# Regrouping the GpSimd set-up of the routing-table constants by start partition, with completion waits between the groups

A Trainium2 kernel in raw Bass, reviewed for correctness before it was run.

## The reference

~~~python
import numpy as np
import jax
import jax.numpy as jnp
def _softmax(x, axis=-1):
    return jax.nn.softmax(x, axis=axis)
def _gelu(x):
    return jax.nn.gelu(x, approximate=True)
def _silu(x):
    return jax.nn.silu(x)
def _sigmoid(x):
    return jax.nn.sigmoid(x)
def _layernorm(x, axis=-1, eps=1e-05):
    m = jnp.mean(x, axis=axis, keepdims=True)
    v = jnp.var(x, axis=axis, keepdims=True)
    return (x - m) / jnp.sqrt(v + eps)
def _scatter_add(tgt, idx, src, axis=0):
    return tgt.at[idx].add(src)
def _segment_sum(src, seg, n):
    return jax.ops.segment_sum(src, seg, n)
kernel_name = 'mk_adj_ffn_d1_adj_r2_d3022d'
def setup_inputs(seed: int=0):
    np.random.seed(seed)
    _w = jnp.asarray
    def _rec_inputs():
        import jax
        import jax.numpy as jnp
        _gk = jax.random.key(seed)
        x = -0.0005207 + 1.001 * jax.random.normal(jax.random.fold_in(_gk, 1), (2048, 128), jnp.float32)
        _w = (1.0 + jnp.arange(2048, dtype=jnp.float32)) ** (-0.5)
        _w = _w / _w.mean()
        _pij = jnp.clip(0.00195312 * _w[:, None] * _w[None, :], 0.0, 1.0)
        _a = jax.random.uniform(jax.random.fold_in(_gk, 2), (2048, 2048)) < _pij
        adj = _a.astype(jnp.int32)
        return (x, adj)
    x, adj = _rec_inputs()
    def _L0_gnn_setup():
        import jax, jax.numpy as jnp
        import numpy as np
        N = 4096
        D_IN = 128
        D_OUT = 128
        NEG_INF = -9000000000000000.0
        key = jax.random.key(seed)
        k1, k2, k3, k4 = jax.random.split(key, 4)
        node_features = jax.random.normal(k1, (N, D_IN), dtype=jnp.float32)
        adjacency_matrix = jax.random.randint(k2, (N, N), 0, 2, dtype=jnp.int32)
        W = jax.random.normal(k3, (D_OUT, D_IN), dtype=jnp.float32) / np.sqrt(D_IN)
        b_W = jnp.zeros((D_OUT,), dtype=jnp.float32)
        a_vec = jax.random.normal(k4, (2 * D_OUT,), dtype=jnp.float32) / np.sqrt(2 * D_OUT)
        b_a = jnp.zeros((1,), dtype=jnp.float32)
        return {'node_features': node_features, 'adjacency_matrix': adjacency_matrix, 'W': W, 'b_W': b_W, 'a_vec': a_vec, 'b_a': b_a}
    _L0_gnn_all = _L0_gnn_setup()
    _L0_gnn_in = {k: v for k, v in _L0_gnn_all.items() if k in ('W', 'b_W', 'a_vec', 'b_a')}
    del _L0_gnn_all
    def _L0_ffn_setup():
        import jax, jax.numpy as jnp
        import numpy as np
        D_IN, D_HID, D_OUT = (128, 256, 128)
        N_EXPERTS, TOP_K = (64, 2)
        B, S = (8, 2048)
        key = jax.random.key(seed)
        ks = jax.random.split(key, 8)
        scale_in = 1.0 / np.sqrt(D_IN)
        scale_hid = 1.0 / np.sqrt(D_HID)
        return {'x': jax.random.normal(ks[0], (B, S, D_IN), dtype=jnp.float32), 'Wr': jax.random.uniform(ks[1], (D_IN, N_EXPERTS), jnp.float32, -scale_in, scale_in), 'br': jax.random.uniform(ks[2], (N_EXPERTS,), jnp.float32, -scale_in, scale_in), 'W1': jax.random.uniform(ks[3], (N_EXPERTS, D_IN, D_HID), jnp.float32, -scale_in, scale_in), 'b1': jax.random.uniform(ks[4], (N_EXPERTS, D_HID), jnp.float32, -scale_in, scale_in), 'W2': jax.random.uniform(ks[5], (N_EXPERTS, D_HID, D_OUT), jnp.float32, -scale_hid, scale_hid), 'b2': jax.random.uniform(ks[6], (N_EXPERTS, D_OUT), jnp.float32, -scale_hid, scale_hid)}
    _L0_ffn_all = _L0_ffn_setup()
    _L0_ffn_in = {k: v for k, v in _L0_ffn_all.items() if k in ('Wr', 'br', 'W1', 'b1', 'W2', 'b2')}
    del _L0_ffn_all
    return {'x': x, 'adj': adj, 'L0_gnn_W': _L0_gnn_in['W'], 'L0_gnn_b_W': _L0_gnn_in['b_W'], 'L0_gnn_a_vec': _L0_gnn_in['a_vec'], 'L0_gnn_b_a': _L0_gnn_in['b_a'], 'L0_ffn_Wr': _L0_ffn_in['Wr'], 'L0_ffn_br': _L0_ffn_in['br'], 'L0_ffn_W1': _L0_ffn_in['W1'], 'L0_ffn_b1': _L0_ffn_in['b1'], 'L0_ffn_W2': _L0_ffn_in['W2'], 'L0_ffn_b2': _L0_ffn_in['b2']}
def reference(x, adj, L0_gnn_W, L0_gnn_b_W, L0_gnn_a_vec, L0_gnn_b_a, L0_ffn_Wr, L0_ffn_br, L0_ffn_W1, L0_ffn_b1, L0_ffn_W2, L0_ffn_b2):
    import jax
    import jax.numpy as jnp
    def _L0_gnn_ref(node_features, adjacency_matrix, W, b_W, a_vec, b_a):
        import jax, jax.numpy as jnp
        import numpy as np
        N = 4096
        D_IN = 128
        D_OUT = 128
        NEG_INF = -9000000000000000.0
        h = node_features @ W.T + b_W
        a1, a2 = (a_vec[:D_OUT], a_vec[D_OUT:])
        e = (h @ a1)[:, None] + (h @ a2)[None, :] + b_a[0]
        e = jnp.where(e > 0, e, 0.2 * e)
        scores = jnp.where(adjacency_matrix > 0, e, jnp.float32(NEG_INF))
        attention = jax.nn.softmax(scores, axis=1)
        h_prime = attention @ h
        return h_prime
    def _L0_ffn_ref(x, Wr, br, W1, b1, W2, b2):
        import jax, jax.numpy as jnp
        import numpy as np
        D_IN, D_HID, D_OUT = (128, 256, 128)
        N_EXPERTS, TOP_K = (64, 2)
        B, S = (8, 2048)
        Bx, Sx, D = x.shape
        xf = x.reshape(-1, D)
        T = xf.shape[0]
        E = Wr.shape[1]
        logits = xf @ Wr + br
        topk_logits, topk_idx = jax.lax.top_k(logits, TOP_K)
        gates = jax.nn.softmax(topk_logits, axis=1)
        combine = jnp.zeros((T, E), xf.dtype).at[jnp.arange(T)[:, None], topk_idx].add(gates)
        out = jnp.zeros((T, W2.shape[-1]), xf.dtype)
        for e in range(E):
            h = jax.nn.relu(xf @ W1[e] + b1[e])
            y = h @ W2[e] + b2[e]
            out = out + combine[:, e:e + 1] * y
        return out.reshape(Bx, Sx, -1)
    x = x + _L0_gnn_ref(_layernorm(x, axis=-1), adj, L0_gnn_W, L0_gnn_b_W, L0_gnn_a_vec, L0_gnn_b_a)
    x = x + _L0_ffn_ref(_layernorm(x, axis=-1)[None], L0_ffn_Wr, L0_ffn_br, L0_ffn_W1, L0_ffn_b1, L0_ffn_W2, L0_ffn_b2)[0]
    return x
_drawn_inputs = setup_inputs
def setup_inputs(seed=0):
    import zlib
    import numpy as np
    out = dict(_drawn_inputs(seed))
    spreads = {'L0_gnn_b_W': (0.0, 0.1)}
    factors = {'L0_ffn_b1': 4.594}
    for name, (base, spread) in spreads.items():
        noise = np.random.default_rng([zlib.crc32(name.encode()), seed]).standard_normal(out[name].shape)
        drawn = base * np.exp(spread * noise) if base else spread * noise
        out[name] = jnp.asarray(drawn.astype(out[name].dtype))
    for name, factor in factors.items():
        out[name] = (out[name] * factor).astype(out[name].dtype)
    return out
~~~

## The kernel before

This version failed with a data race:

~~~text
RaceCondition: Serialization hazard (Pool instruction with Q7 core 0 writing SBUF partitions 64-79 then Pool instruction with Q7 core 4 writing SBUF partitions 64-79): the earlier instruction is Pool instruction #51 and engine Pool is only synchronized with Pool instructions through #25 when the current instruction issues; two Q7 cores both reading, or both writing, the same 16 SBUF partitions at the same time can corrupt data and hang the Pool engine (seen on trn2 hardware). Make the Pool engine wait for the earlier instruction's completion before it issues the current one.
Earlier instruction:
I-167 :  PL TensorCopy out=[dt.float32@r_blk_set+6144:[[96, 1], [1, 96]]] in=[dt.float32@iota_p_set+8192:[[128, 1], [1, 96]]] 
Current instruction:
I-171 :  PL Iota out=[dt.int32@steps_i_set+128:[[160, 128], [1, 32]]] pattern=[[128, 32]] base=0 channel_multiplier=1  update:S[s_pl]++1
~~~

Parts that the change does not touch are left out, as marked.

~~~python
from contextlib import ExitStack
import concourse.bass as bass
from concourse import mybir
def build(nc, x, adj, weights, biases, w1, b1, w2, b2, out):
    F32, BF16, I32, U32 = mybir.dt.float32, mybir.dt.bfloat16, mybir.dt.int32, mybir.dt.uint32
    ALU, ACT = mybir.AluOpType, mybir.ActivationFunctionType
    AX = mybir.AxisListType
    P = 128
    N, D = x.shape
    T = N // P
    E = b2.shape[0]
    HID = w2.shape[2] * P
    HB = HID // P
    TOPK = 2
    GRP = 4
    START = [0, 4, 8, 11, 14, T]
    NG = len(START) - 1
    SIZE = [START[q + 1] - START[q] for q in range(NG)]
    SLOT = [0, GRP, 0, 3, 6]
    COUNTED = 3
    TURNED = [7, 11, 14, T, T + 2]
    CHOSEN = [9, 13, 15, T + 1, T + 3]
    CB = 4
    ROW = D + 2
    ID_COL, GATE_COL = D, D + 1
    NB = TOPK * N // P
    PAIRS = NB + E - 1
    UH, UY, UG = 4, 2, 8
    UW, RING, LATE = 4, 48, 4
    PACK = 4
    WORDS = -(-PAIRS // PACK)
    TAB = PACK * WORDS
    assert TOPK * E == P and TAB <= P and NB <= 32 and E <= 64
    EPS = 1e-5
    SLOPE = 0.2
    PENALTY = 2.0 ** 53
    HIGHEST = 3.0e38
    MAGIC = 1.5 * 2.0 ** 23
    ROUND = (P - 1) / (2.0 * P)
    ctx = ExitStack()
    with ctx:
        def sb(name, shape, dt=F32):
            return ctx.enter_context(nc.sbuf_tensor(name, shape, dt))
        def sem(name):
            return ctx.enter_context(nc.semaphore(name))
        table = nc.dram_tensor("table", (E * N, ROW), I32, kind="Internal").ap()
        result = nc.dram_tensor("result", (TOPK * N, D), F32, kind="Internal").ap()
        HEAD = 8
# ... lines 49 to 63 left out
        carve = carver([0])
        w1_all = carve(RING * HID)
        w1s = w1_all.rearrange("p (e h) -> p e h", e=RING)
        combT = w1_all[:, 0:N]
        w1u = carve(UW * HID).rearrange("p (u h) -> p u h", u=UW)
        y_all = carve(NB * D).rearrange("p (b d) -> p b d", b=NB)
        xT_all = carve(NB * P)
        hT = carve(UH * HB * P).rearrange("p (u b i) -> p u b i", u=UH, b=HB)
        b1p = carve(HB * TAB).rearrange("p (b i) -> p b i", b=HB)
        words = carve(2 * WORDS).bitcast(I32).rearrange("p (k i) -> p k i", k=2)[0:1, :, :]
        above, mask = (carve(TAB) for _ in range(2))
        w_later, w_here, w_done = (carve(NB)[0:E, :] for _ in range(3))
        in_block = carve(P)[0:E, :]
        gidx = carve(NB).bitcast(I32)
        rtab = carve(NB).bitcast(I32)[0:1, :]
        comb = carve(T * TOPK * E).rearrange("p (t k e) -> p t k e", t=T, k=TOPK)
        zl = xT_all.rearrange("p (k t d) -> p k t d", k=TOPK, t=T)
        xh, xhT = z_r[:, 1, :].rearrange("p (t d) -> p t d", t=T), z_r[:, 2, :]
        s8 = sb("s8", [P, T])
        xs = sb("xs", [P, T, D])
        w2s = sb("w2s", [P, RING, HB, D])
        rows_out = sb("rows_out", [P, T, TOPK, ROW])
        rows_in = rows_out[:, :, :, :].rearrange("p t k w -> p (t k) w")
# ... lines 87 to 91 left out
        ones = sb("ones", [P, P], BF16)
        iota_p = sb("iota_p", [P, P])
        iota_i = sb("iota_i", [P, P], I32)
        iota_e, iota_b = iota_p[:, 0:E], iota_p[:, 0:NB]
        ones_f = sb("ones_f", [E, P])
        before_f = sb("before_f", [E + 1, E])
        upto_f = sb("upto_f", [E + 1, E])
        steps_i = sb("steps_i", [P, TAB + 2 * NB], I32)
        steps = sb("steps", [P, TAB + 2 * NB])
        pair_of, block_at, slot_at = steps[0:E, 0:TAB], steps[0:E, TAB:TAB + NB], steps[:, TAB + NB:TAB + 2 * NB]
        part = sb("part", [E, P])
        side = sb("side", [E + 1, P])
        wide = sb("wide", [E, P])
        radix = sb("radix", [E + 1, 2 * PACK])
        turn_e = sb("turn_e", [E, 1])
        edge = sb("edge", [E + 1, 1])
        mark = sb("mark", [E, 2])
        frac = sb("frac", [E, 1])
        num = sb("num", [E, 3])
        r_lo, r_hi, r_blk = (sb(f"r_{k}", [E + 1, TAB]) for k in ("lo", "hi", "blk"))
        r_slot, r_hot = (sb(f"r_{k}", [E, TAB]) for k in ("slot", "hot"))
        b1_s = sb("b1_s", [E, HID])
        pidx_i = sb("pidx_i", [P, 1], I32)
# ... lines 115 to 150 left out
        bank = [ctx.enter_context(nc.psum_tensor(f"bank{i}", [P, 512], F32)) for i in range(8)]
# ... lines 152 to 155 left out
        d_w2 = sem("d_w2")
        d_late1 = [sem(f"d_late1_{i}") for i in range((E - RING) // LATE)]
        d_late2 = [sem(f"d_late2_{i}") for i in range((E - RING) // LATE)]
        d_adj = [sem(f"d_adj{i}") for i in range(4)]
        d_put = sem("d_put")
# ... lines 161 to 221 left out
        s_zero = sem("s_zero")
        s_tri = sem("s_tri")
        e_g = [sem(f"e_g{i}") for i in range(UG)]
        e_w = sem("e_w")
# ... lines 226 to 250 left out
        def load_words(engine, name, k, i0, i1):
            regs = [engine.alloc_register(f"{name}{i}") for i in range(i0, i1)]
            engine.load(regs, words[0:1, k, i0:i1])
            return [engine.snap(r, min_val=0, max_val=(32, 64)[k] ** PACK - 1) for r in regs]
        def block_of(engine, regs, p):
            return engine.snap(regs[p // PACK] // 32 ** (p % PACK) % 32, min_val=0, max_val=NB - 1)
        def slot_of(engine, regs, p):
            return nc.s_assert_within(regs[p // PACK] // 64 ** (p % PACK) % 64, 0, RING - 1,
                                      skip_runtime_bounds_check_because="slots are below RING by construction")
        @block.sync
        def _(sp):
            xt = x.rearrange("(t p) d -> p t d", p=P)
            for c in range(4):
                sp.dma_start(xs[:, 4 * c:4 * c + 4, :], xt[:, 4 * c:4 * c + 4, :]).then_inc(d_x[c], 16)
            for t in range(8, T):
                sp.wait_ge(s_lk, t - 3)
                e0, ne = (t - 8) * (RING // 8), RING // 8
                sp.dma_start(w2s[:, e0:e0 + ne, :, :], w2[:, e0:e0 + ne, :, :]).then_inc(d_w2, 16)
            for c in range(RING // HEAD):
                if c == 1:
                    sp.wait_ge(s_z, T)
                if c == RING // HEAD - 1:
                    sp.wait_ge(s_lk, T - 1)
                e0 = c * HEAD
                sp.dma_start(w1s[:, e0:e0 + HEAD, :], w1[:, e0:e0 + HEAD, :]).then_inc(d_w1, 16)
            for c in range((E - RING) // LATE):
                e0, u0 = RING + c * LATE, c * LATE
                done = NB + u0 + LATE - 1
                sp.wait_ge(e_w, done)
                sp.dma_start(w1s[:, u0:u0 + LATE, :], w1[:, e0:e0 + LATE, :]).then_inc(d_late1[c], 16)
                sp.wait_ge(e_y, done)
                sp.dma_start(w2s[:, u0:u0 + LATE, :, :], w2[:, e0:e0 + LATE, :, :]).then_inc(d_late2[c], 16)
            sp.wait_ge(e_put, 16 * NB)
            zt = result.rearrange("(k p t) d -> p k t d", k=TOPK, p=P)
            for c in range(4):
                sp.dma_start(zl[:, :, 4 * c:4 * c + 4, :], zt[:, :, 4 * c:4 * c + 4, :]).then_inc(d_z[c], 16)
            ot = out.rearrange("(t p) d -> p t d", p=P)
            for c in range(4):
                sp.wait_ge(s_f2, c + 1)
                sp.dma_start(ot[:, 4 * c:4 * c + 4, :], xs[:, 4 * c:4 * c + 4, :]).then_inc(d_out, 16)
            sp.wait_ge(d_out, 64)
        @block.gpsimd
        def _(pool):
            def link(ins, n=[0]):
                n[0] += 1
                ins.then_inc(s_pl, 1)
                pool.wait_ge(s_pl, n[0])
            def load(t):
                if t >= 4:
                    pool.wait_ge(s_pen, t - 3)
                pool.dma_start(adj_r[:, t % 4, :], adj[t * P:(t + 1) * P, :]).then_inc(d_adj[t % 4], 16)
            pool.memset(expo[:, :], -0.5)
            link(pool.memset(ident[:, :], 0.0))
            pool.affine_select(out=ident[:, :], in_=ident[:, :], compare_op=ALU.not_equal, fill=1.0,
                               base=0, pattern=[[-1, P]], channel_multiplier=1).then_inc(s_const, 1)
            pool.memset(h[:, :, D + 1:D + 2], 1.0).then_inc(s_pool, 1)
            link(pool.memset(ones[:, :], 1.0))
            pool.affine_select(out=before[:, :], in_=ones[:, :], compare_op=ALU.is_gt, fill=0.0,
                               base=0, pattern=[[1, P]], channel_multiplier=-1).then_inc(s_pool, 1)
            pool.affine_select(out=upto[:, :], in_=ones[:, :], compare_op=ALU.is_ge, fill=0.0,
                               base=0, pattern=[[1, P]], channel_multiplier=-1).then_inc(s_pool, 1)
            pool.iota(iota_i[:, :], pattern=[[1, P]], base=0, channel_multiplier=0)
            pool.iota(ids[:, :, :], pattern=[[1, T], [N, TOPK]], base=0, channel_multiplier=T)
            link(pool.iota(pidx_i[:, :], pattern=[[1, 1]], base=0, channel_multiplier=1))
            pool.tensor_copy(iota_p[:, :], iota_i[:, :])
            pool.tensor_copy(pidx[:, :], pidx_i[:, :])
            pool.memset(cnt[:, 0, :], 0.0).then_inc(s_pool, 1)
            for c in range(4):
                pool.wait_ge(s_stat, c + 1)
                ct = slice(4 * c, 4 * c + 4)
                pool.tensor_tensor(rstd[:, ct], ve[:, ct], expo[:, ct], ALU.pow).then_inc(s_rstd, 1)
                load(c)
            def rstd_of(t):
                pool.wait_ge(s_mv2, t + 1)
                pool.tensor_scalar(ve2[:, t:t + 1], mv2[:, t, 1:2], EPS, None, ALU.add).then_inc(s_ve2, 1)
                pool.wait_ge(s_ve2, t + 1)
                pool.tensor_tensor(rstd2[:, t:t + 1], ve2[:, t:t + 1], expo[:, 0:1], ALU.pow).then_inc(s_rstd2, 1)
                pool.wait_ge(s_rstd2, t + 1)
                pool.tensor_scalar(nm2[:, t:t + 1], mv2[:, t, 0:1], rstd2[:, t:t + 1], -1.0, ALU.mult, ALU.mult).then_inc(s_nm2, 1)
            def counts(q):
                pool.wait_ge(s_both, q + 1)
                b = both[:, kept(q), :]
                acc = cnt[:, q, :]
                for g in range(SIZE[q] - 1):
                    link(pool.tensor_tensor(cnt_t[:, g % 2, :], acc, b[:, g, :], ALU.add))
                    acc = cnt_t[:, g % 2, :]
                pool.tensor_tensor(cnt[:, q + 1, :], acc, b[:, SIZE[q] - 1, :], ALU.add).then_inc(s_cnt, 1)
            def place(q, t):
                pool.wait_ge(s_pos, q + 1)
                for k in range(TOPK):
                    pool.indirect_dma_start(table[:, :], bass.IndirectOffsetOnAxis(pos[:, t, k:k + 1], 0),
                                            rows_out[:, t, k, :].bitcast(I32), None).then_inc(d_put, 16)
            load(4)
            pool.memset(ones_f[:, :], 1.0)
            pool.tensor_copy(before_f[0:E, :], before[0:E, 0:E])
            pool.memset(before_f[E:E + 1, :], 1.0)
            pool.tensor_copy(upto_f[0:E, :], upto[0:E, 0:E])
            pool.memset(upto_f[E:E + 1, :], 1.0)
            pool.memset(edge[E:E + 1, :], -ROUND)
            pool.memset(side[0:E, :], 1.0)
            pool.memset(side[E:E + 1, :], -float(P))
            pool.memset(wide[:, :], float(P))
            for j in range(PACK):
                pool.memset(radix[0:E, j:j + 1], -(32.0 ** j))
                pool.memset(radix[E:E + 1, j:j + 1], 32.0 ** j)
                pool.memset(radix[0:E, PACK + j:PACK + j + 1], 64.0 ** j)
            for into in (r_lo, r_hi, r_blk):
                pool.tensor_copy(into[E:E + 1, :], iota_p[E:E + 1, 0:TAB])
            pool.tensor_scalar(part[:, :], iota_p[0:E, :], -1.0 / P, ROUND, ALU.mult, ALU.add)
            pool.iota(steps_i[0:E, 0:TAB], pattern=[[1, TAB]], base=int(MAGIC), channel_multiplier=-1)
            pool.iota(steps_i[0:E, TAB:TAB + NB], pattern=[[1, NB]], base=int(MAGIC), channel_multiplier=0)
            link(pool.iota(steps_i[:, TAB + NB:TAB + 2 * NB], pattern=[[P, NB]], base=0, channel_multiplier=1))
            pool.tensor_copy(steps[0:E, 0:TAB + NB], steps_i[0:E, 0:TAB + NB])
            pool.tensor_copy(slot_at, steps_i[:, TAB + NB:TAB + 2 * NB])
            link(pool.memset(turn_e[:, :], 1.0))
            pool.affine_select(out=turn_e[:, :], in_=turn_e[:, :], compare_op=ALU.not_equal, fill=1.0 - RING,
                               base=1 - RING, pattern=[[1, 1]], channel_multiplier=1).then_inc(s_tri, 1)
            for s in range(T + 5):
                if 0 <= s - 3 < T:
                    rstd_of(s - 3)
                if s + 5 < T:
                    load(s + 5)
                for q in range(NG):
                    if s == CHOSEN[q] and q < COUNTED:
                        counts(q)
                    for j in range(SIZE[q]):
                        if s == CHOSEN[q] + 1 + (j if q == 0 else j // 2 if q == 1 else 0):
                            place(q, START[q] + j)
            pool.wait_ge(s_gidx, 1)
            pool.wait_ge(d_put, 16 * TOPK * T)
            for b in range(NB):
                if b >= UG:
                    pool.wait_ge(e_g[b % UG], 16 * (b // UG))
                pool.indirect_dma_start(rows_in[:, b, :].bitcast(I32), None, table[:, :],
                                        bass.IndirectOffsetOnAxis(gidx[:, b:b + 1], 0)).then_inc(e_g[b % UG], 16)
            pool.wait_ge(s_tab, 1)
            for b in range(NB):
                pairs_through = pool.value_load(rtab[:, b:b + 1], min_val=1, max_val=PAIRS)
                pool.wait_ge(e_acc, pairs_through)
                pool.nop(nofuse=True)
                pool.tensor_scalar(y_all[:, b, :], y_all[:, b, :], rows_in[:, b, GATE_COL:GATE_COL + 1], None, ALU.mult).then_inc(e_gated, 1)
                pool.wait_ge(e_gated, b + 1)
                pool.indirect_dma_start(result[:, :], bass.IndirectOffsetOnAxis(rows_in[:, b, ID_COL:ID_COL + 1].bitcast(I32), 0),
                                        y_all[:, b, :], None).then_inc(e_put, 16)
        @block.scalar
        def _(act):
            act.dma_start(wts[:, :], weights).then_inc(d_small, 16)
            act.dma_start(bss[:, :], biases.to_broadcast([P, D + 1 + E])).then_inc(d_small, 16)
            for k in range(TOPK):
                act.dma_start(b2_s[k * E:(k + 1) * E, :], b2).then_inc(d_small, 16)
            act.dma_start(b1_s[:, :], b1).then_inc(d_small, 16)
            for b in range(4):
                act.wait_ge(s_xT, b + 1)
                act.activation(xhT[:, 512 * b:512 * b + 512], bank[b][:, :], ACT.Copy).then_inc(s_xTs, 1)
            for b in range(4):
                act.wait_ge(s_tr, b + 1)
                act.activation(trow[:, 512 * b:512 * b + 512], bank[b][:, :], ACT.Copy, scale=-1.0).then_inc(s_trs, 1)
            def scores(t):
                if t == 0:
                    act.wait_ge(s_s8, 1)
                act.wait_ge(s_z, t + 1)
                act.activation(r8[:, t:t + 1], tneg[:, t:t + 1], ACT.Relu, bias=s8[:, t:t + 1], scale=SLOPE - 1.0).then_inc(s_rv, 1)
                act.wait_ge(s_rv, t + 1)
                act.activation(c_lo[:, t:t + 1], tneg[:, t:t + 1], ACT.Identity, bias=r8[:, t:t + 1], scale=-SLOPE).then_inc(s_lo, 1)
                act.wait_ge(s_lo, t + 1)
                act.activation(low(t), z_r[:, t % 3, :], ACT.Identity, bias=c_lo[:, t:t + 1], scale=SLOPE).then_inc(s_low, 1)
            def evac(t):
                for b in range(4):
                    act.wait_ge(s_pt, 4 * t + b + 1)
                    if t >= 2:
                        act.wait_ge(s_o, t - 1)
                    act.activation(pt_r[:, t % 2, CB * b:CB * b + CB, :].rearrange("p c i -> p (c i)"),
                                   bank[b][:, :], ACT.Exp, scale=-1.0).then_inc(s_ea, 1)
            def norm(t):
                act.wait_ge(s_nm2, t + 1)
                act.activation(rows_out[:, t, :, 0:D],
                               xs[:, t, :].rearrange("p (k d) -> p k d", k=1).to_broadcast([P, TOPK, D]),
                               ACT.Identity, bias=nm2[:, t:t + 1], scale=rstd2[:, t:t + 1]).then_inc(s_row, 1)
            def route_a(q):
                act.wait_ge(s_x2t, q + 1)
                n = SIZE[q] * P
                act.activation(x2T[:, 0:n], M0[:, 0:n], ACT.Copy).then_inc(s_x2s, 1)
            def route_b(q):
                n = SIZE[q]
                act.wait_ge(s_gd, q + 1)
                act.activation(ge[:, 0:n], gd[:, 0:n], ACT.Exp).then_inc(s_ge, 1)
            for s in range(T + 4):
                if s < T:
                    scores(s)
                if 4 <= s <= T:
                    norm(s - 4)
                if 1 <= s <= T:
                    evac(s - 1)
                if T <= s < T + 3:
                    norm(s - 3)
                for q in range(NG):
                    if s == TURNED[q]:
                        route_a(q)
                    if s == CHOSEN[q]:
                        route_b(q)
            for k in range(2):
                act.activation(y_all[:, 16 * k:16 * k + 16, :],
                               ident[:, :].rearrange("p (b d) -> p b d", b=1).to_broadcast([P, 16, D]), ACT.Copy, scale=0.0).then_inc(s_zero, 1)
            act.wait_ge(s_tp, 6)
            act.activation(b1p[:, :, :], bank[5][:, 0:HB * TAB].rearrange("p (b i) -> p b i", b=HB), ACT.Copy).then_inc(s_b1, 1)
            def x_evac(b):
                act.wait_ge(e_xt, b + 1)
                act.activation(xT_all[:, P * b:P * b + P], xp(b), ACT.Copy).then_inc(e_xts, 1)
            def relu(p):
                act.wait_ge(e_h, p + 1)
                act.activation(hT[:, p % UH, 0, :], hp(p, 0), ACT.Relu, bias=b1p[:, 0, p:p + 1]).then_inc(e_ha, 1)
            def fetch(p):
                if RING <= p < E and (p - RING) % LATE == 0:
                    act.wait_ge(d_late1[(p - RING) // LATE], 16)
                if p >= UW:
                    act.wait_ge(e_h, p - UW + 1)
                u = slot_of(act, slots, p)
                act.activation(w1u[:, p % UW, :], w1s[:, bass.ds(u, 1), :].rearrange("p e h -> p (e h)"), ACT.Copy).then_inc(e_w, 1)
            act.wait_ge(d_w1, 16 * (RING // HEAD))
            act.wait_ge(s_tab, 1)
            slots = load_words(act, "act_u", 1, 0, WORDS)
# ... lines 472 to 476 left out
            for p in range(PAIRS):
                relu(p)
                if p + 2 < NB:
                    x_evac(p + 2)
                if p + UW - 1 < PAIRS:
# ... lines 482 to 486 left out
        def _(dve):
            chain = [0]
            def link(ins):
                chain[0] += 1
                ins.then_inc(s_dve, 1)
                dve.wait_ge(s_dve, chain[0])
            def stats(c):
                dve.wait_ge(d_x[c], 16)
                for t in range(4 * c, 4 * c + 4):
                    ins = dve.bn_stats(st[:, t, :], xs[:, t, :])
                link(ins)
                for t in range(4 * c, 4 * c + 4):
                    ins = dve.bn_aggr(mv[:, t, :], st[:, t, :])
                link(ins)
                dve.tensor_scalar(ve[:, 4 * c:4 * c + 4], mv[:, 4 * c:4 * c + 4, 1], EPS, None, ALU.add).then_inc(s_stat, 1)
            def scale(c):
                dve.wait_ge(s_rstd, c + 1)
                for t in range(4 * c, 4 * c + 4):
                    ins = dve.tensor_scalar(xh[:, t, :], xs[:, t, :], mv[:, t, 0:1], rstd[:, t:t + 1], ALU.subtract, ALU.mult)
                ins.then_inc(s_norm, 1)
            def h_evac(c):
                dve.wait_ge(s_h, c + 1)
                dve.tensor_tensor(h[:, 2 * c:2 * c + 2, 0:D + 1],
                                  bank[4 + c % 4][:, 0:2 * (D + 1)].rearrange("p (t d) -> p t d", t=2),
                                  hbias[:, :].rearrange("p (t d) -> p t d", t=1).to_broadcast([P, 2, D + 1]),
                                  ALU.add).then_inc(s_hs, 1)
            stats(0)
            stats(1)
            dve.wait_ge(d_small, 16 * 5)
            dve.tensor_copy(a2rep[:, :], a_s[:, 1:2].to_broadcast([P, P]))
            dve.tensor_copy(bwrep[:, :], bw_c[:, 0:1].to_broadcast([P, P]))
            dve.tensor_tensor(a_sum[:, :], a_s[:, 0:1], a_s[:, 1:2], ALU.add).then_inc(s_prep, 1)
            scale(0)
            stats(2)
# ... lines 521 to 524 left out
            dve.tensor_copy(wt_s[:, D:D + 1], bank[5][:, 0:1])
            dve.tensor_tensor(hbias[:, D:D + 1], bank[6][:, 0:1], hbias[:, D:D + 1], ALU.add).then_inc(s_was, 1)
            def penalty(t):
                dve.wait_ge(d_adj[t % 4], 16 * (t // 4 + 1))
                if t >= 2:
                    dve.wait_ge(s_z, t - 1)
                dve.tensor_scalar(pen[:, t % 2, :], adj_r[:, t % 4, :], 0, PENALTY, ALU.is_le, ALU.mult).then_inc(s_pen, 1)
            def scores(t):
                if t == 0:
# ... lines 534 to 537 left out
                dve.tensor_tensor_reduce(out=z_r[:, t % 3, :], in0=pen[:, t % 2, :], in1=trow[:, :], scale=1.0,
                                         scalar=HIGHEST, op0=ALU.add, op1=ALU.min, accum_out=tneg[:, t:t + 1]).then_inc(s_z, 1)
            def leaky(t):
                dve.wait_ge(s_low, t + 1)
                z = z_r[:, t % 3, :]
                dve.scalar_tensor_tensor(z, z, tneg[:, t:t + 1], low(t), ALU.subtract, ALU.min).then_inc(s_lk, 1)
            def residual(t):
# ... lines 545 to 547 left out
                dve.scalar_tensor_tensor(xs[:, t, :], OB[t % 2][:, 0:D], rinv[:, t:t + 1], xs[:, t, :],
                                         ALU.mult, ALU.add).then_inc(s_x1, 1)
                dve.wait_ge(s_x1, t + 1)
                dve.bn_stats(st2[:, t, :], xs[:, t, :]).then_inc(s_st2, 1)
                dve.wait_ge(s_st2, t + 1)
                dve.bn_aggr(mv2[:, t, :], st2[:, t, :]).then_inc(s_mv2, 1)
            def top2(q):
                n = SIZE[q]
                dve.wait_ge(s_lgp, q + 1)
                dve.tensor_tensor(lg[:, 0:n, :], M0[:, 0:n * E].rearrange("p (g e) -> p g e", g=n),
                                  br_s[:, :].rearrange("p (g e) -> p g e", g=1).to_broadcast([P, n, E]), ALU.add).then_inc(s_lg, 1)
                dve.wait_ge(s_lg, q + 1)
                for g in range(n):
                    ins = dve.max(top8[:, g, :], lg[:, g, :])
                link(ins)
                dve.tensor_tensor(gd[:, 0:n], top8[:, 0:n, 1], top8[:, 0:n, 0], ALU.subtract).then_inc(s_gd, 1)
                for g in range(n):
                    ins = dve.max_index(idx8[:, g, :], top8[:, g, :], lg[:, g, :])
                link(ins)
                rows = slice(START[q], START[q + 1])
                link(dve.tensor_copy(idxf[:, rows, :], idx8[:, 0:n, 0:TOPK]))
                if q >= 2:
                    dve.wait_ge(s_cnt, min(q - 1, 2))
                for k in range(TOPK):
                    ins = dve.tensor_tensor(hot[:, k, kept(q), :],
                                            iota_e[:, :].rearrange("p (g e) -> p g e", g=1).to_broadcast([P, n, E]),
                                            idxf[:, rows, k:k + 1].to_broadcast([P, n, E]), ALU.is_equal)
                link(ins)
                dve.tensor_tensor(both[:, kept(q), :], hot[:, 0, kept(q), :], hot[:, 1, kept(q), :], ALU.add).then_inc(s_both, 1)
            def place(q):
                n = SIZE[q]
                rows = slice(START[q], START[q + 1])
                dve.wait_ge(s_ge, q + 1)
                link(dve.tensor_scalar(gs[:, 0:n], ge[:, 0:n], 1.0, None, ALU.add))
                link(dve.reciprocal(gate[:, 0, rows], gs[:, 0:n]))
                dve.tensor_tensor(gate[:, 1, rows], ge[:, 0:n], gate[:, 0, rows], ALU.mult).then_inc(s_gate, 1)
                dve.wait_ge(s_rk, q + 1)
                for k in range(TOPK):
                    ins = dve.tensor_tensor(rk[:, k, 0:n, :], M1[:, 0:n * E].rearrange("p (g e) -> p g e", g=n),
                                            hot[:, k, kept(q), :], ALU.mult)
                link(ins)
                link(dve.tensor_reduce(rank[:, :, 0:n], rk[:, :, 0:n, :], AX.X, ALU.add))
                link(dve.scalar_tensor_tensor(posf[:, :, 0:n], idxf[:, rows, :].rearrange("p g k -> p k g"), float(N),
                                              rank[:, :, 0:n], ALU.mult, ALU.add))
                dve.wait_ge(s_gate, q + 1)
                dve.tensor_copy(rows_out[:, rows, :, ID_COL].bitcast(I32), ids[:, rows, :])
                dve.tensor_copy(rows_out[:, rows, :, GATE_COL], gate[:, :, rows].rearrange("p k g -> p g k"))
                dve.tensor_copy(pos[:, rows, :].rearrange("p g k -> p k g"), posf[:, :, 0:n]).then_inc(s_pos, 1)
            def base(q):
                dve.wait_ge(s_b2, q + 1)
                xq = xs[:, START[q]:START[q + 1], :].rearrange("p g d -> p (g d)")
                dve.tensor_tensor(xq, xq, bank[q][:, 0:SIZE[q] * P], ALU.add).then_inc(s_base, 1)
            scale(2)
            h_evac(0)
# ... lines 602 to 609 left out
            dve.wait_ge(s_hs, 8)
            dve.tensor_scalar(s8[:, :], h[:, :, D], 1.0 - SLOPE, None, ALU.mult).then_inc(s_s8, 1)
            scores(0)
            dve.wait_ge(s_pool, 4)
# ... lines 614 to 628 left out
            first_e, last_e = mark[:, 0:1], mark[:, 1:2]
            dve.wait_ge(s_tri, 1)
            dve.wait_ge(s_tp, 1)
            dve.tensor_scalar(edge[0:E, :], M0[0:E, 0:1], 1.0 / P, None, ALU.mult).then_inc(s_edge, 1)
            dve.tensor_copy(c_e, M0[0:E, 0:1])
            dve.tensor_scalar(side_e, M0[0:E, 0:1], float(P), None, ALU.add)
            dve.tensor_scalar(w_e, M0[0:E, 0:1], -1.0, float(N), ALU.mult, ALU.add).then_inc(s_num, 1)
            dve.wait_ge(s_tp, 2)
            dve.tensor_scalar(mark[:, :], M0[0:E, 1:3], MAGIC, MAGIC + NB - 1, ALU.add, ALU.min).then_inc(s_mark, 1)
            dve.wait_ge(s_mark, 1)
            dve.wait_ge(s_num, 1)
            dve.scalar_tensor_tensor(frac[:, :], last_e, MAGIC, M0[0:E, 2:3], ALU.subtract, ALU.subtract).then_inc(s_frac, 1)
            dve.tensor_scalar(w_later, block_at, last_e, w_e, ALU.is_gt, ALU.mult)
            dve.tensor_scalar(w_here, block_at, last_e, w_e, ALU.is_equal, ALU.mult)
            dve.tensor_scalar(w_done, block_at, last_e, None, ALU.is_ge)
            dve.wait_ge(s_frac, 1)
            dve.tensor_scalar(in_block, part[:, :], frac[:, :], None, ALU.is_le).then_inc(s_where, 1)
            dve.tensor_scalar(r_blk[0:E, :], pair_of, last_e, None, ALU.is_gt)
            dve.tensor_scalar(r_slot[:, :], pair_of, last_e, turn_e[:, :], ALU.is_gt, ALU.mult).then_inc(s_step, 1)
            dve.wait_ge(s_step, 1)
            dve.tensor_scalar(r_lo[0:E, :], pair_of, last_e, side_e, ALU.is_gt, ALU.mult)
            dve.tensor_scalar(r_hi[0:E, :], pair_of, first_e, c_e, ALU.is_ge, ALU.mult)
            dve.scalar_tensor_tensor(r_hot[:, :], pair_of, first_e, r_blk[0:E, :], ALU.is_ge, ALU.subtract).then_inc(s_step, 1)
            dve.wait_ge(s_tp, 3)
            dve.tensor_tensor(gidx, M1[:, 0:NB], slot_at, ALU.add).then_inc(s_gidx, 1)
            dve.scalar_tensor_tensor(rtab, iota_b[0:1, :], 1.0, M1[0:1, NB:2 * NB], ALU.add, ALU.add)
            dve.wait_ge(s_tp, 4)
            dve.tensor_copy(words, bank[4][0:1, 0:2 * WORDS].rearrange("p (k i) -> p k i", k=2)).then_inc(s_tab, 1)
            dve.wait_ge(s_tp, 5)
            lo, hi = (bank[4][:, (1 + k) * P:(1 + k) * P + TAB] for k in range(2))
            dve.tensor_scalar(above, lo, pidx[:, :], None, ALU.is_le).then_inc(s_above, 1)
            dve.wait_ge(s_above, 1)
            dve.scalar_tensor_tensor(mask, hi, pidx[:, :], above, ALU.is_gt, ALU.mult).then_inc(s_mask, 1)
            dve.wait_ge(s_mask, 1)
            def relu(p):
                dve.wait_ge(e_h, p + 1)
                dve.tensor_scalar(hT[:, p % UH, 1, :], hp(p, 1), b1p[:, 1, p:p + 1], 0.0, ALU.add, ALU.max).then_inc(e_hb, 1)
            def gather(p, b):
                dve.wait_ge(e_y, p + 1)
                if p:
                    dve.wait_ge(e_acc, p)
                y = y_all[:, bass.ds(b, 1), :].rearrange("p b d -> p (b d)")
                dve.scalar_tensor_tensor(y, yp(p), mask[:, p:p + 1], y, ALU.mult, ALU.add).then_inc(e_acc, 1)
            dve.wait_ge(s_zero, 2)
            dve.wait_ge(s_tab, 1)
# ... lines 674 to 677 left out
            for p in range(PAIRS):
# ... lines 679 to 681 left out
                if p < T:
                    for k in range(TOPK):
                        ins = dve.tensor_scalar(comb[:, p, k, :], iota_e, idxf[:, p, k:k + 1], gate[:, k, p:p + 1], ALU.is_equal, ALU.mult)
                    if p == T - 1:
                        ins.then_inc(s_comb, 1)
            for q in range(NG):
                base(q)
            for c in range(4):
                dve.wait_ge(d_z[c], 16)
                if c == 0:
                    dve.wait_ge(s_base, NG)
                for k, done in enumerate((s_f1, s_f2)):
                    ct = slice(4 * c, 4 * c + 4)
                    dve.tensor_tensor(xs[:, ct, :], zl[:, k, ct, :], xs[:, ct, :], ALU.add).then_inc(done, 1)
                    dve.wait_ge(done, c + 1)
        @block.tensor
        def _(pe):
# ... lines 699 to 801 left out
            ins.then_inc(s_tp, 1)
            pe.wait_ge(s_tri, 1)
            pe.wait_ge(s_edge, 1)
            pe.matmul(M0[0:E, 1:2], before_f[:, :], edge[:, :], start=True, stop=True)
            pe.matmul(M0[0:E, 2:3], upto_f[:, :], edge[:, :], start=True, stop=True).then_inc(s_tp, 1)
            pe.wait_ge(s_where, 1)
            pe.matmul(M1[:, 0:NB], ones_f[:, :], w_later, start=True, stop=False)
            pe.matmul(M1[:, 0:NB], in_block, w_here, start=False, stop=True)
            pe.matmul(M1[0:1, NB:2 * NB], ones_f[:, 0:1], w_done, start=True, stop=True).then_inc(s_tp, 1)
            pe.wait_ge(s_step, 1)
            for j in range(PACK):
                pe.matmul(bank[4][0:1, 0:WORDS], radix[:, j:j + 1], r_blk[:, j:TAB:PACK], start=(j == 0), stop=(j == PACK - 1))
            for j in range(PACK):
                ins = pe.matmul(bank[4][0:1, WORDS:2 * WORDS], radix[0:E, PACK + j:PACK + j + 1], r_slot[:, j:TAB:PACK],
                                start=(j == 0), stop=(j == PACK - 1))
            ins.then_inc(s_tp, 1)
            pe.wait_ge(s_step, 2)
            pe.matmul(bank[4][:, P:P + TAB], side[:, :], r_lo[:, :], start=True, stop=True)
            pe.matmul(bank[4][:, 2 * P:2 * P + TAB], side[:, :], r_hi[:, :], start=True, stop=False)
            pe.matmul(bank[4][:, 2 * P:2 * P + TAB], wide[:, :], r_blk[0:E, :], start=False, stop=True).then_inc(s_tp, 1)
            for b in range(HB):
                ins = pe.matmul(bank[5][:, b * TAB:(b + 1) * TAB], b1_s[:, b * P:(b + 1) * P], r_hot[:, :], start=True, stop=True)
            ins.then_inc(s_tp, 1)
            def take(b):
# ... lines 826 to 829 left out
            def up(p):
                pe.wait_ge(e_w, p + 1)
                pe.wait_ge(e_xts, min(p, NB - 1) + 1)
                if p >= 2:
                    pe.wait_ge(e_ha, p - 1)
# ... lines 835 to 839 left out
            def down(p):
                if RING <= p < E and (p - RING) % LATE == 0:
                    pe.wait_ge(d_late2[(p - RING) // LATE], 16)
                u = slot_of(pe, slots, p)
                pe.wait_ge(e_ha, p + 1)
# ... lines 845 to 853 left out
            HALF = WORDS // 2
# ... lines 855 to 863 left out
            for p in range(PAIRS):
                if p + 3 < NB:
                    take(p + 3)
                if p == PACK * HALF:
                    slots += load_words(pe, "pe_u", 1, HALF, WORDS)
                if p + 2 < PAIRS:
# ... lines 870 to 883 left out
def kernel(**inputs):
# ... lines 885 to 902 left out
    aps = [nc.dram_tensor(f"in_{k}", v.shape, mybir.dt.from_np(v.dtype), kind="ExternalInput").ap() for k, v in arrays.items()]
    out = nc.dram_tensor("out", a["x"].shape, mybir.dt.float32, kind="ExternalOutput").ap()
# ... lines 905 to 908 left out
~~~

## The change

The GpSimd block builds the constants for the expert-routing tables: triangular matrices with an extra row E, radix weights, step tables and ring-turn factors. Instructions that start at partition 0 now run first, the step tables are built and copied over all 128 partitions, and a linked wait closes that group. Only then do the writes to row E (partition 64) run, and a wait on `s_tri` closes them before the main loop. No two Q7 cores then serve partitions 64-79 without a completion wait between them.

~~~diff
--- before.py
+++ after.py
@@ -342,30 +342,32 @@
                                             rows_out[:, t, k, :].bitcast(I32), None).then_inc(d_put, 16)
             load(4)
             pool.memset(ones_f[:, :], 1.0)
             pool.tensor_copy(before_f[0:E, :], before[0:E, 0:E])
-            pool.memset(before_f[E:E + 1, :], 1.0)
             pool.tensor_copy(upto_f[0:E, :], upto[0:E, 0:E])
-            pool.memset(upto_f[E:E + 1, :], 1.0)
-            pool.memset(edge[E:E + 1, :], -ROUND)
             pool.memset(side[0:E, :], 1.0)
-            pool.memset(side[E:E + 1, :], -float(P))
             pool.memset(wide[:, :], float(P))
             for j in range(PACK):
                 pool.memset(radix[0:E, j:j + 1], -(32.0 ** j))
+                pool.memset(radix[0:E, PACK + j:PACK + j + 1], 64.0 ** j)
+            pool.tensor_scalar(part[:, :], iota_p[0:E, :], -1.0 / P, ROUND, ALU.mult, ALU.add)
+            pool.memset(turn_e[:, :], 1.0)
+            pool.iota(steps_i[:, 0:TAB], pattern=[[1, TAB]], base=int(MAGIC), channel_multiplier=-1)
+            pool.iota(steps_i[:, TAB:TAB + NB], pattern=[[1, NB]], base=int(MAGIC), channel_multiplier=0)
+            link(pool.iota(steps_i[:, TAB + NB:TAB + 2 * NB], pattern=[[P, NB]], base=0, channel_multiplier=1))
+            pool.affine_select(out=turn_e[:, :], in_=turn_e[:, :], compare_op=ALU.not_equal, fill=1.0 - RING,
+                               base=1 - RING, pattern=[[1, 1]], channel_multiplier=1)
+            link(pool.tensor_copy(steps[:, :], steps_i[:, :]))
+            pool.memset(before_f[E:E + 1, :], 1.0)
+            pool.memset(upto_f[E:E + 1, :], 1.0)
+            pool.memset(edge[E:E + 1, :], -ROUND)
+            pool.memset(side[E:E + 1, :], -float(P))
+            for j in range(PACK):
                 pool.memset(radix[E:E + 1, j:j + 1], 32.0 ** j)
-                pool.memset(radix[0:E, PACK + j:PACK + j + 1], 64.0 ** j)
             for into in (r_lo, r_hi, r_blk):
-                pool.tensor_copy(into[E:E + 1, :], iota_p[E:E + 1, 0:TAB])
-            pool.tensor_scalar(part[:, :], iota_p[0:E, :], -1.0 / P, ROUND, ALU.mult, ALU.add)
-            pool.iota(steps_i[0:E, 0:TAB], pattern=[[1, TAB]], base=int(MAGIC), channel_multiplier=-1)
-            pool.iota(steps_i[0:E, TAB:TAB + NB], pattern=[[1, NB]], base=int(MAGIC), channel_multiplier=0)
-            link(pool.iota(steps_i[:, TAB + NB:TAB + 2 * NB], pattern=[[P, NB]], base=0, channel_multiplier=1))
-            pool.tensor_copy(steps[0:E, 0:TAB + NB], steps_i[0:E, 0:TAB + NB])
-            pool.tensor_copy(slot_at, steps_i[:, TAB + NB:TAB + 2 * NB])
-            link(pool.memset(turn_e[:, :], 1.0))
-            pool.affine_select(out=turn_e[:, :], in_=turn_e[:, :], compare_op=ALU.not_equal, fill=1.0 - RING,
-                               base=1 - RING, pattern=[[1, 1]], channel_multiplier=1).then_inc(s_tri, 1)
+                ins = pool.tensor_copy(into[E:E + 1, :], iota_p[E:E + 1, 0:TAB])
+            ins.then_inc(s_tri, 1)
+            pool.wait_ge(s_tri, 1)
             for s in range(T + 5):
                 if 0 <= s - 3 < T:
                     rstd_of(s - 3)
                 if s + 5 < T:
~~~

## The check

The check is the build for the chip, then a run in the instruction-level simulator with its race detector on. The run must end, and the outputs must be finite and agree with the reference within bounds. The ways it can end:

A. it passes
B. a data race: two accesses to the same memory (SBUF, PSUM or DRAM) that nothing orders, a PSUM bank conflict among them
C. a semaphore race: a wait that different increments can meet, or an increment or clear that is not ordered with a wait and can change what the wait sees
D. deadlock or hang: instructions wait on each other for ever, whether the build finds the cycle, the simulator stops, or the run times out
E. NaN or inf turns up in an output or on the way
F. wrong values: finite, but they differ from the reference by more than the check allows
G. a read of memory that was never written or still holds another tile's data, or an access out of bounds
H. the build refuses the kernel: no space, an operand or instruction that the hardware rules do not allow, or a check of the builder such as low-precision accumulation
I. the chip stops the program with an error

## The review, before the run

**The reported hazard.** An instruction starting at partition 64 uses Q7 core 0 there, while a 128-partition instruction uses core 4.
- `link(pool.tensor_copy(steps[:, :], steps_i[:, :]))` now precedes every `[E:E + 1]` write. `pool.wait_ge(s_tri, 1)` follows the last one, so later 128-partition work is ordered too.
- Everything before the link starts at partition 0, so the core mapping agrees.
- The three copies read `iota_p[E:E + 1]`, which core 4 wrote, but after the link. Closed.

**Semaphores of the change.** `s_pl` still gets five set-up increments, each waited on by `link`. `s_tri` still gets one, now on the `r_blk` copy, the last of the group. PE and DVE waits on `s_tri` therefore cover `before_f`, `upto_f`, `edge`, `side`, `radix`, `turn_e` and `steps`. Safe.

**Values of the change.** TAB = 96 and NB = 32, so `steps` has 160 columns. The first 64 partitions hold the same integers as before. MAGIC ± 127 is exact in fp32, and the extra partitions are not read. `turn_e` is memset before one link and selected after it. Safe.

**The consumers.** The old run stopped early, so the table section after `s_tri` was never exercised there.

*M0.* DVE increments `s_edge` on the `edge` instruction alone. It then reads the same bank three more times: `tensor_copy(c_e, M0[0:E, 0:1])`, `side_e` and `w_e`. PE waits only on `s_tri` and `s_edge` before `pe.matmul(M0[0:E, 1:2], before_f...)`. The columns differ, but bank and quadrants are the same, and `s_num`, which covers those reads, is not waited on by PE. The Trainium skill's PSUM page says a TensorE write and a VectorE access in one bank and quadrant collide even at disjoint columns.

*bank[4].* `s_tp` 4 releases DVE to read `bank[4][0:1, 0:2 * WORDS]`. PE's next wait is `s_step` 2, which DVE raised before it even waited for `s_tp` 3. So PE writes `bank[4][:, P:P + TAB]` with nothing ordering it against the `words` copy. Quadrant 0 is shared.

*M1.* All three matmuls finish before `s_tp` 3, and DVE reads afterwards. Safe as far as the code is shown. `b1p` uses bank[5], apart from the `lo`/`hi` reads. Safe.

*DVE chain.* `s_mark`, `s_num`, `s_frac`, `s_step`, `s_above` and `s_mask` order each read after its write. Safe.

**Counts in the last loop.** `rtab` is `b + 1 + #(last_e <= b)`. `last_e` is clipped to NB - 1 = 31, so at b = 31 all 64 experts count, giving 31 + 1 + 64 = 96. PAIRS is 32 + 63 = 95. `gather` appears to run once per pair, so `e_acc` ends at 95. `pool.wait_ge(e_acc, pairs_through)` would then never be met for block 31, and `max_val=PAIRS` is exceeded too. For b < 31 the formula is exact. This is a second fault, reached much later than the bank accesses.

**Numerics.** ROUND = 127/256 makes the MAGIC rounding a floor, since all sums are multiples of 1/256. Packed words stay below 2^24. `in_block` gives i >= end - P*last exactly. Safe.

**Least trusted place.** The M0 accesses after `s_edge`: the order is missing in plain code and they come first. If the detector accepts disjoint columns of one bank, the `rtab` value at b = 31 is next, as a hang or a failed bounds check.

Chances: A 0.10, B 0.50, C 0.02, D 0.25, E 0.01, F 0.03, G 0.03, H 0.01, I 0.05.

Forecast: B

## The result

The version failed with a data race.

~~~text
PsumBankConflict: PSUM bank conflict (core 0): PE WRITE(bank6) and the earlier DVE READ(bank6) both use PSUM bank 6, partitions 0-31, and nothing orders them: the earlier instruction is DVE instruction #311 and engine PE is only synchronized with DVE instructions through #308. Two engines may not access one 2048-byte PSUM bank within the same 32-partition quadrant at the same time, reads included and whether or not their bytes overlap (here partitions 0-63 on DVE and 0-63 on PE): the bank is one single-ported RAM per partition and the hardware does not arbitrate. On trn2 the NEFF runs to completion and NRT reports TRAINIUM_NC_ERROR_TYPE_PSUM_COLLISION (NRT_EXEC_COMPLETED_WITH_ERR, code 1004), a colliding read can return corrupted data and a colliding Activation or DVE write is mostly dropped; measured for every pairing of a PE write, an Activation read or write and a DVE read or write in one block, clean across quadrants and across banks. Order the two with a semaphore wait, or put them on different banks. (neuron-cc's scheduler fences such pairs, in a pass concourse does not run; Tile serializes the accesses to each PSUM bank.)
Prior Instruction I-3328 : DVE TensorScalarPtr out=[dt.float32@num_set+2:[[3, 64], [1, 1]]] in=[dt.float32@bank6_set:[[512, 64], [1, 1]], -1, 2048] op0=AluOpType.mult reverse0=False op1=AluOpType.add reverse1=False apply_transpose=False is_tensor_scalar_addr=False is_scalar_tensor_tensor=False is_tensor_tensor_scan=False negate_second_output=False  update:S[s_num]++1
Current Instruction I-5844 :  PE Matmult wait:S[s_edge]>=1 out=[dt.float32@bank6_set+1:[[512, 64], [1, 1]]] in=[dt.float32@edge_set:[[1, 65], [1, 1]], dt.float32@before_f_set:[[64, 65], [1, 64]]] start_tensor_calc=True stop_tensor_calc=True tile_size=(128, 64) tile_position=(0, 0) 
~~~

## The repair

A later version passed the same check. Against the failing version:

~~~diff
--- before.py
+++ after.py
@@ -144,18 +144,19 @@
         posf = sb("posf", [P, TOPK, GRP])
         pos = sb("pos", [P, T, TOPK], I32)
         gd = sb("gd", [P, GRP])
         ge = sb("ge", [P, GRP])
         gs = sb("gs", [P, GRP])
         gate = sb("gate", [P, TOPK, T])
         nm2 = sb("nm2", [P, T])
         bank = [ctx.enter_context(nc.psum_tensor(f"bank{i}", [P, 512], F32)) for i in range(8)]
         OB, M0, M1 = bank[4:6], bank[6], bank[7]
+        ends, coded, sides, b1_at = bank[0][0:E, 0:2], bank[4][0:1, 0:2 * WORDS], bank[5], bank[3][:, 0:HB * TAB]
         d_x = [sem(f"d_x{i}") for i in range(4)]
         d_small = sem("d_small")
         d_w1 = sem("d_w1")
         d_w2 = sem("d_w2")
         d_late1 = [sem(f"d_late1_{i}") for i in range((E - RING) // LATE)]
         d_late2 = [sem(f"d_late2_{i}") for i in range((E - RING) // LATE)]
         d_adj = [sem(f"d_adj{i}") for i in range(4)]
         d_put = sem("d_put")
         s_const = sem("s_const")
@@ -448,19 +449,19 @@
                 for q in range(NG):
                     if s == TURNED[q]:
                         route_a(q)
                     if s == CHOSEN[q]:
                         route_b(q)
             for k in range(2):
                 act.activation(y_all[:, 16 * k:16 * k + 16, :],
                                ident[:, :].rearrange("p (b d) -> p b d", b=1).to_broadcast([P, 16, D]), ACT.Copy, scale=0.0).then_inc(s_zero, 1)
             act.wait_ge(s_tp, 6)
-            act.activation(b1p[:, :, :], bank[5][:, 0:HB * TAB].rearrange("p (b i) -> p b i", b=HB), ACT.Copy).then_inc(s_b1, 1)
+            act.activation(b1p[:, :, :], b1_at.rearrange("p (b i) -> p b i", b=HB), ACT.Copy).then_inc(s_b1, 1)
             def x_evac(b):
                 act.wait_ge(e_xt, b + 1)
                 act.activation(xT_all[:, P * b:P * b + P], xp(b), ACT.Copy).then_inc(e_xts, 1)
             def relu(p):
                 act.wait_ge(e_h, p + 1)
                 act.activation(hT[:, p % UH, 0, :], hp(p, 0), ACT.Relu, bias=b1p[:, 0, p:p + 1]).then_inc(e_ha, 1)
             def fetch(p):
                 if RING <= p < E and (p - RING) % LATE == 0:
                     act.wait_ge(d_late1[(p - RING) // LATE], 16)
@@ -630,40 +631,40 @@
             c_e, side_e, w_e = (num[:, k:k + 1] for k in range(3))
             first_e, last_e = mark[:, 0:1], mark[:, 1:2]
             dve.wait_ge(s_tri, 1)
             dve.wait_ge(s_tp, 1)
             dve.tensor_scalar(edge[0:E, :], M0[0:E, 0:1], 1.0 / P, None, ALU.mult).then_inc(s_edge, 1)
             dve.tensor_copy(c_e, M0[0:E, 0:1])
             dve.tensor_scalar(side_e, M0[0:E, 0:1], float(P), None, ALU.add)
             dve.tensor_scalar(w_e, M0[0:E, 0:1], -1.0, float(N), ALU.mult, ALU.add).then_inc(s_num, 1)
             dve.wait_ge(s_tp, 2)
-            dve.tensor_scalar(mark[:, :], M0[0:E, 1:3], MAGIC, MAGIC + NB - 1, ALU.add, ALU.min).then_inc(s_mark, 1)
+            dve.tensor_scalar(mark[:, :], ends, MAGIC, MAGIC + NB - 1, ALU.add, ALU.min).then_inc(s_mark, 1)
             dve.wait_ge(s_mark, 1)
             dve.wait_ge(s_num, 1)
-            dve.scalar_tensor_tensor(frac[:, :], last_e, MAGIC, M0[0:E, 2:3], ALU.subtract, ALU.subtract).then_inc(s_frac, 1)
+            dve.scalar_tensor_tensor(frac[:, :], last_e, MAGIC, ends[:, 1:2], ALU.subtract, ALU.subtract).then_inc(s_frac, 1)
             dve.tensor_scalar(w_later, block_at, last_e, w_e, ALU.is_gt, ALU.mult)
             dve.tensor_scalar(w_here, block_at, last_e, w_e, ALU.is_equal, ALU.mult)
             dve.tensor_scalar(w_done, block_at, last_e, None, ALU.is_ge)
             dve.wait_ge(s_frac, 1)
             dve.tensor_scalar(in_block, part[:, :], frac[:, :], None, ALU.is_le).then_inc(s_where, 1)
             dve.tensor_scalar(r_blk[0:E, :], pair_of, last_e, None, ALU.is_gt)
             dve.tensor_scalar(r_slot[:, :], pair_of, last_e, turn_e[:, :], ALU.is_gt, ALU.mult).then_inc(s_step, 1)
             dve.wait_ge(s_step, 1)
             dve.tensor_scalar(r_lo[0:E, :], pair_of, last_e, side_e, ALU.is_gt, ALU.mult)
             dve.tensor_scalar(r_hi[0:E, :], pair_of, first_e, c_e, ALU.is_ge, ALU.mult)
             dve.scalar_tensor_tensor(r_hot[:, :], pair_of, first_e, r_blk[0:E, :], ALU.is_ge, ALU.subtract).then_inc(s_step, 1)
             dve.wait_ge(s_tp, 3)
             dve.tensor_tensor(gidx, M1[:, 0:NB], slot_at, ALU.add).then_inc(s_gidx, 1)
             dve.scalar_tensor_tensor(rtab, iota_b[0:1, :], 1.0, M1[0:1, NB:2 * NB], ALU.add, ALU.add)
             dve.wait_ge(s_tp, 4)
-            dve.tensor_copy(words, bank[4][0:1, 0:2 * WORDS].rearrange("p (k i) -> p k i", k=2)).then_inc(s_tab, 1)
+            dve.tensor_copy(words, coded.rearrange("p (k i) -> p k i", k=2)).then_inc(s_tab, 1)
             dve.wait_ge(s_tp, 5)
-            lo, hi = (bank[4][:, (1 + k) * P:(1 + k) * P + TAB] for k in range(2))
+            lo, hi = (sides[:, k * P:k * P + TAB] for k in range(2))
             dve.tensor_scalar(above, lo, pidx[:, :], None, ALU.is_le).then_inc(s_above, 1)
             dve.wait_ge(s_above, 1)
             dve.scalar_tensor_tensor(mask, hi, pidx[:, :], above, ALU.is_gt, ALU.mult).then_inc(s_mask, 1)
             dve.wait_ge(s_mask, 1)
             def relu(p):
                 dve.wait_ge(e_h, p + 1)
                 dve.tensor_scalar(hT[:, p % UH, 1, :], hp(p, 1), b1p[:, 1, p:p + 1], 0.0, ALU.add, ALU.max).then_inc(e_hb, 1)
             def gather(p, b):
                 dve.wait_ge(e_y, p + 1)
@@ -798,37 +799,37 @@
                         route_b(q)
                     if s == CHOSEN[q] - 1:
                         route_c(q)
             total = earlier(NG)
             for n, c in enumerate(total):
                 ins = pe.matmul(M0[0:E, 0:1], c, ones[:, 0:1], start=(n == 0), stop=(n == len(total) - 1))
             ins.then_inc(s_tp, 1)
             pe.wait_ge(s_tri, 1)
             pe.wait_ge(s_edge, 1)
-            pe.matmul(M0[0:E, 1:2], before_f[:, :], edge[:, :], start=True, stop=True)
-            pe.matmul(M0[0:E, 2:3], upto_f[:, :], edge[:, :], start=True, stop=True).then_inc(s_tp, 1)
+            pe.matmul(ends[:, 0:1], before_f[:, :], edge[:, :], start=True, stop=True)
+            pe.matmul(ends[:, 1:2], upto_f[:, :], edge[:, :], start=True, stop=True).then_inc(s_tp, 1)
             pe.wait_ge(s_where, 1)
             pe.matmul(M1[:, 0:NB], ones_f[:, :], w_later, start=True, stop=False)
             pe.matmul(M1[:, 0:NB], in_block, w_here, start=False, stop=True)
-            pe.matmul(M1[0:1, NB:2 * NB], ones_f[:, 0:1], w_done, start=True, stop=True).then_inc(s_tp, 1)
+            pe.matmul(M1[0:1, NB:2 * NB], ones_f[0:E - 1, 0:1], w_done[0:E - 1, :], start=True, stop=True).then_inc(s_tp, 1)
             pe.wait_ge(s_step, 1)
             for j in range(PACK):
-                pe.matmul(bank[4][0:1, 0:WORDS], radix[:, j:j + 1], r_blk[:, j:TAB:PACK], start=(j == 0), stop=(j == PACK - 1))
+                pe.matmul(coded[:, 0:WORDS], radix[:, j:j + 1], r_blk[:, j:TAB:PACK], start=(j == 0), stop=(j == PACK - 1))
             for j in range(PACK):
-                ins = pe.matmul(bank[4][0:1, WORDS:2 * WORDS], radix[0:E, PACK + j:PACK + j + 1], r_slot[:, j:TAB:PACK],
+                ins = pe.matmul(coded[:, WORDS:2 * WORDS], radix[0:E, PACK + j:PACK + j + 1], r_slot[:, j:TAB:PACK],
                                 start=(j == 0), stop=(j == PACK - 1))
             ins.then_inc(s_tp, 1)
             pe.wait_ge(s_step, 2)
-            pe.matmul(bank[4][:, P:P + TAB], side[:, :], r_lo[:, :], start=True, stop=True)
-            pe.matmul(bank[4][:, 2 * P:2 * P + TAB], side[:, :], r_hi[:, :], start=True, stop=False)
-            pe.matmul(bank[4][:, 2 * P:2 * P + TAB], wide[:, :], r_blk[0:E, :], start=False, stop=True).then_inc(s_tp, 1)
+            pe.matmul(sides[:, 0:TAB], side[:, :], r_lo[:, :], start=True, stop=True)
+            pe.matmul(sides[:, P:P + TAB], side[:, :], r_hi[:, :], start=True, stop=False)
+            pe.matmul(sides[:, P:P + TAB], wide[:, :], r_blk[0:E, :], start=False, stop=True).then_inc(s_tp, 1)
             for b in range(HB):
-                ins = pe.matmul(bank[5][:, b * TAB:(b + 1) * TAB], b1_s[:, b * P:(b + 1) * P], r_hot[:, :], start=True, stop=True)
+                ins = pe.matmul(b1_at[:, b * TAB:(b + 1) * TAB], b1_s[:, b * P:(b + 1) * P], r_hot[:, :], start=True, stop=True)
             ins.then_inc(s_tp, 1)
             def take(b):
                 pe.wait_ge(e_g[b % UG], 16 * (b // UG + 1))
                 if b >= 2:
                     pe.wait_ge(e_xts, b - 1)
                 pe.transpose(xp(b), rows_in[:, b, 0:D], ident[:, :]).then_inc(e_xt, 1)
             def up(p):
                 pe.wait_ge(e_w, p + 1)
                 pe.wait_ge(e_xts, min(p, NB - 1) + 1)
~~~

## Which parts matter

Each of these was run through the same check:

- only the part of the repair at lines 153 to 153 (from `d_x = [sem(f"d_x{i}") for i in range(4)]`) of the failing version: failed with a data race, as before
- the repair without its part at lines 457 to 457 (from `act.activation(b1p[:, :, :], bank[5][:, 0:HB * TAB].rearrange("p (b i)`) of the failing version: failed with a data race ("PsumBankConflict: PSUM bank conflict (core 0): Activation READ(bank5) and the earlier DVE READ(bank5) both use PSUM bank 5, partitions 0-31, and nothing orders them: the earlier instruction is DVE instruction #327 and engine Activation is only synchronized with DVE instructions through #322. Two engines may not access one 2048-byte PSUM bank within the same 32-partition quadrant at the same time, reads included and whether or not their bytes overlap (here partitions 0-127 on DVE and 0-127 on Activation): the bank is one single-ported RAM per partition an")
- the repair without its part at lines 639 to 642 (from `dve.tensor_scalar(mark[:, :], M0[0:E, 1:3], MAGIC, MAGIC + NB - 1, ALU`) of the failing version: read memory that it had not written, or went out of bounds ("RuntimeError: Attempt to read data for DRAM tensor table accessed memory that's uninitialized")
- the repair without its part at lines 658 to 660 (from `dve.tensor_copy(words, bank[4][0:1, 0:2 * WORDS].rearrange("p (k i) ->`) of the failing version: read memory that it had not written, or went out of bounds ("RuntimeError: Attempt to read data for psum tensor bank4 (id: 5) accessed memory that's partially uninitialized")
- the repair without its part at lines 807 to 808 (from `pe.matmul(M0[0:E, 1:2], before_f[:, :], edge[:, :], start=True, stop=T`) of the failing version: failed with a data race, as before
- the repair without its part at lines 812 to 825 (from `pe.matmul(M1[0:1, NB:2 * NB], ones_f[:, 0:1], w_done, start=True, stop`) of the failing version: failed with a data race ("PsumBankConflict: PSUM bank conflict (core 0): DVE READ(bank4) and the earlier PE WRITE(bank4) both use PSUM bank 4, partitions 0-31, and nothing orders them: the earlier instruction is PE instruction #661 and engine DVE is only synchronized with PE instructions through #659. Two engines may not access one 2048-byte PSUM bank within the same 32-partition quadrant at the same time, reads included and whether or not their bytes overlap (here partitions 0-127 on PE and 0-0 on DVE): the bank is one single-ported RAM per partition and the hardware does not ar")

## Why

**The fault.** It lies in the table section of the DVE and PE blocks, where one increment is attached too early. On DVE, four instructions in a row read column 0 of `M0`, which is bank 6:
- the `edge` instruction, which carries `.then_inc(s_edge, 1)`;
- `dve.tensor_copy(c_e, M0[0:E, 0:1])`;
- the `side_e` instruction;
- the `w_e` instruction, which carries `.then_inc(s_num, 1)`.

PE waits for `s_tri` and then runs `pe.wait_ge(s_edge, 1)`. That wait covers DVE only through the `edge` instruction. The next line, `pe.matmul(M0[0:E, 1:2], before_f[:, :], edge[:, :], start=True, stop=True)`, writes column 1 of the same bank on the same partitions 0-63. PE never waits on `s_num` there.

**The message.** It counts out exactly. PE is synchronised through DVE #308, and the conflicting read is #311, whose output `num_set+2` and update `S[s_num]++1` identify it as `w_e`. That is three instructions after `edge`: `c_e`, `side_e`, `w_e`. Different columns do not help, because the rule goes by bank and 32-partition quadrant.

**Relation to the change.** The change touched only the GpSimd block. The earlier run stopped at the Pool hazard, before `s_tri` was raised, and PE waits on `s_tri` before this matmul. The regrouping let the run reach an older fault. The repair leaves the regrouped lines as they are and passes.

**What cures it.** Three parts work together:
- the definition `ends = bank[0][0:E, 0:2]` (line 153);
- the two matmuls that now write `ends` (807 to 808);
- the `mark` and `frac` reads of `ends` (639 to 642).

PE now writes bank 0 while DVE reads bank 6, so these two accesses need no order. This is a cure, not a silenced check. Line 153 alone, or everything without 807 to 808, fails as before. Without 639 to 642 the conflict is gone, but `mark` reads columns that the new code no longer fills, and the run ends in an uninitialised read of `table`.

**The other parts concern other faults.**
- *Bank 4.* Without 812 to 825 the run stops on a DVE read of bank 4 against a PE write. The reader on partition 0 fits the `words` copy, and the writer on partitions 0-127 fits the `side` and `wide` matmuls. PE's `pe.wait_ge(s_step, 2)` does not wait for that copy. The failing version has this hazard too, later than the reported one. Moving those results to `sides`, bank 5, removes it.
- *Reads that follow the move.* Without 658 to 660, DVE reads part of bank 4 that is no longer written.
- *`b1_at`.* It follows from the same move. With `sides` in bank 5, no wait orders the ScalarE read of bank 5 with DVE's `lo` and `hi` reads there; the run without line 457 reports DVE #327, which counted from `w_e` at #311 is the `mask` instruction, the reader of `hi`. In the failing version those reads were in bank 4.
- *`w_done[0:E - 1, :]`.* This corrects a count. At block 31 all 64 experts satisfied `is_ge`, giving 31 + 1 + 64 = 96 against PAIRS = 95. With 63 rows it is 95. No run isolates this edit, since its part also holds the bank 4 edits. What the old count would have done is not run.

**Smaller repair for the reported conflict, not run.** Add `pe.wait_ge(s_num, 1)` before the first `M0[0:E, 1:2]` matmul. The bank 4 hazard and the count would remain.

## On a chip

It could do harm on a chip. The Trainium skill's PSUM page says a TensorE write and a VectorE read in the same bank and quadrant at once raise `PSUM_COLLISION`, end the run with status 1004 and can give the reader wrong data, which here would be `c_e`, `side_e` or `w_e`. Whether the two overlap in time in this kernel is not run on hardware.

## The review in hindsight

The review was right in letter and in place. The deciding step was to list what follows the increment: "DVE increments `s_edge` on the `edge` instruction alone. It then reads the same bank three more times". It then compared that with PE's waits and noted that PE does not wait on `s_num`. The tool's #308 and #311 are those same instructions.

It also judged by bank and quadrant, not by column, which is the rule the tool applies.

The bank 4 hazard it named was confirmed by the run without lines 812 to 825. Its count of 96 against 95 agrees with the repair's `w_done[0:E - 1, :]`, though no run isolates that edit.

Its closing of the Pool hazard holds as well: the repair leaves those lines untouched and passes. No real flaw shows in the steps. The chance of 0.50 for B was low for two unordered accesses already read out of the code.

## What to carry to other kernels

When an engine signals after the first of several reads of a PSUM bank, an engine that next writes that bank in a shared quadrant must wait for the last read, even if it writes other columns. Check PSUM by bank and 32-partition quadrant, and count the reads that come after the increment. When a result moves to another bank, check that bank's readers again: here the reads of `sides` in bank 5 had no order with the `b1p` read until that moved too. A change that clears one race may only let the run reach code that no earlier run exercised.
